# A change to a kernel

A Trainium2 kernel in raw Bass. Each change is traced through the code before it is run; then its result is given, and at the end why.

## The inputs

The reference program's inputs, by name, type and shape:

~~~text
L0_attn_hidden_states: float32 [4, 512, 256]
L0_attn_Wq: float32 [256, 2048]
L0_attn_Wk: float32 [256, 512]
L0_attn_Wv: float32 [256, 512]
L0_attn_Wo: float32 [2048, 256]
L0_ffn_gate_w: float32 [8, 256]
L0_ffn_w_gate: float32 [8, 256, 176]
L0_ffn_w_up: float32 [8, 256, 176]
L0_ffn_w_down: float32 [8, 176, 256]
~~~

## The kernel

This version passes the check below. Parts that the changes do not touch are left out, as marked.

~~~python
from contextlib import ExitStack
import concourse.bass as bass
from concourse import mybir
F32 = mybir.dt.float32
F32R = mybir.dt.float32r
I32 = mybir.dt.int32
BF16 = mybir.dt.bfloat16
ALU = mybir.AluOpType
ACT = mybir.ActivationFunctionType
AX_X = mybir.AxisListType.X
P128 = 128
B, N, HID = 4, 512, 256
H, KV, D = 16, 4, 128
GQ = H // KV
C = N // P128
NG = B * KV
NU = NG * C
KT2 = HID // P128
QKV = GQ * D + 2 * D
# ... lines 20 to 23 left out
E, F = 8, 176
TILES = B * N // P128
TPB = N // P128
PEEL = 7
ROUTE = NG - 8
SETS = ((0, 3 * TPB), (3 * TPB, TILES))
MOST = [b - a for a, b in SETS]
FULL = -(-(2 * P128 * MOST[0] - E * (P128 - 1)) // P128)
SHARED = 2 * MOST[0] + E
NT = (2 * P128 * TILES + E * (P128 - 1)) // P128
SUMMED = (4, 6, 7, 8, 10, 11, 12, 13, 14, 15)
ADDED = tuple(t for t in range(TILES) if t not in SUMMED)
ROW = HID + 2
BODY = slice(0, HID)
GUW = KT2 * 2 * F
DNW = 2 * HID
TAIL = F - P128
# ... lines 41 to 46 stand in the diff
WJOB = QKV
def later(eng, sem, value):
    if isinstance(value, int) and value <= 0:
        return
    eng.wait_ge(sem, value)
def tri(c):
    return c * (c + 1) // 2
def layer_kernel(nc, x_rows, x_cols, wqkv, wo_in, wgu, wdn, gate, rope_cos, rope_sin, cmat, cmask, slot_x, plane, out):
    with ExitStack() as ctx:
        def sb(name, shape, dt):
            return ctx.enter_context(nc.sbuf_tensor(name, shape, dt))
        def pb(name, shape):
            return ctx.enter_context(nc.psum_tensor(name, shape, F32))
# ... lines 60 to 73 stand in the diff
        sin = sb("sin", [P128, C, D], F32)
        gate_w = sb("gate_w", [P128, KT2 * E], F32)
        cm = sb("cm", [P128, 3 * P128 + 2 + MOST[0] + NT + TILES * E + TILES], F32)
# ... lines 77 to 98 left out
        rqT = sb("rqT", [P128, GQ * P128], F32)
        k0T = sb("k0T", [P128, P128], F32)
        rq_hi = sb("rq_hi", [P128, GQ * P128], F32R)
        rq_lo = sb("rq_lo", [P128, GQ * P128], F32R)
# ... lines 103 to 109 left out
        oT_hi = sb("oT_hi", [P128, GQ * P128], F32R)
        oT_lo = sb("oT_lo", [P128, GQ * P128], F32R)
# ... lines 112 to 137 left out
        rk2 = sb("rk2", [P128, TPB * E * E], F32)
# ... lines 139 to 141 left out
        before = sb("before", [P128, TILES * E], F32)
        place = sb("place", [P128, MOST[0] * E + E], F32)
        slot = sb("slot", [P128, MOST[0] * E], F32)
# ... lines 145 to 150 left out
        whole = sb("whole", [P128, E], F32)
        jump = sb("jump", [P128, E], F32)
        rest = sb("rest", [P128, E], F32)
        base128 = sb("base128", [P128, E], F32)
# ... lines 155 to 161 left out
        wts = sb("wts", [P128, 2, TILES], F32)
        nmr = sb("nmr", [P128, TILES], F32)
        prf = pr[:, :, :].rearrange("p a b -> p (a b)")
        wTf = wT[:, :, :].rearrange("p a b -> p (a b)")
        qkvf = qkv[:, :, :].rearrange("p a b -> p (a b)")
# ... lines 167 to 180 stand in the diff
        xs_hi = ring_hi[:, 0:1024].rearrange("p (c k n) -> p c k n", c=C, k=KT2)
        xs_lo = ring_lo[:, 0:1024].rearrange("p (c k n) -> p c k n", c=C, k=KT2)
        S = pb("S", [P128, 4, 512])
        PR = pb("PR", [P128, 1024])
# ... lines 185 to 187 left out
        def total_of(t):
            return sum_banks[SUMMED.index(t) % 8][:, 0:HID] if t in SUMMED else acc[:, t, BODY]
        s_w0 = [sem("s_w0a"), sem("s_w0b")]
        s_wor = sem("s_wor")
        s_sphi, s_splo = sem("s_sphi"), sem("s_splo")
        s_job = [sem("s_job0"), sem("s_job1")]
        s_jhi, s_jlo = sem("s_jhi"), sem("s_jlo")
        s_cst, s_xin, s_tab = (sem(n) for n in ("s_cst", "s_xin", "s_tab"))
        s_xr = [sem("s_xr0"), sem("s_xr1")]
        s_xhs, s_xls = sem("s_xhs"), sem("s_xls")
        s_proj, s_cp, s_mx, s_eq, s_na, s_ea, s_ln = (sem(n) for n in ("s_proj", "s_cp", "s_mx", "s_eq", "s_na", "s_ea", "s_ln"))
        s_re, s_gl, s_rt, s_rp = (sem(n) for n in ("s_re", "s_gl", "s_rt", "s_rp"))
        s_g, s_gc, s_eg, s_qd, s_wf = (sem(n) for n in ("s_g", "s_gc", "s_eg", "s_qd", "s_wf"))
        s_trq, s_trd, s_trk, s_rqT, s_rql, s_qdT, s_kT = (sem(n) for n in ("s_trq", "s_trd", "s_trk", "s_rqT", "s_rql", "s_qdT", "s_kT"))
        s_sc, s_nm, s_exp, s_rl, s_pn = (sem(n) for n in ("s_sc", "s_nm", "s_exp", "s_rl", "s_pn"))
        s_at, s_am, s_pt, s_wta, s_wtd = (sem(n) for n in ("s_at", "s_am", "s_pt", "s_wta", "s_wtd"))
        s_v, s_o, s_kv, s_kvr, s_U, s_oT, s_oTl, s_op, s_acc = (sem(n) for n in ("s_v", "s_o", "s_kv", "s_kvr", "s_U", "s_oT", "s_oTl", "s_op", "s_acc"))
        s_bn, s_ve, s_rs = ([None] + [sem(f"{n}{i}") for i in (1, 2)] for n in ("s_bn", "s_ve", "s_rs"))
# ... lines 206 to 212 stand in the diff
        s_th, s_hT, s_dn, s_yo, s_pad = (sem(n) for n in ("s_th", "s_hT", "s_dn", "s_yo", "s_pad"))
# ... lines 214 to 232 stand in the diff
        TURN_AT = {k + 1: t for k, t in STATS_AT.items()}
        LOGITS_AT = {k + 2: t for k, t in STATS_AT.items()}
        COMPARE_AT = {("late", 9): 0, ("late", 13): 1, ("late", 20): 2}
# ... lines 236 to 250 stand in the diff
            return t[:, bass.ds(e, 1), a:b].rearrange("p o n -> p (o n)")
        def slot_rows(t, q):
            return t[q * P128:(q + 1) * P128, :]
        def taken(eng, t):
            if t in SUMMED:
                eng.wait_ge(s_pc, SUMMED.index(t) + 1)
            elif t >= 0:
                eng.wait_ge(s_cb, ADDED.index(t) + 1)
# ... lines 259 to 283 left out
        def _(sp):
# ... lines 285 to 289 left out
            def load_job(j):
                later(sp, s_jlo, j - 1)
                sp.dma_start(job_stage(j), jobs[j][0]).then_inc(s_job[j % 2], 16)
            load_x(0, 0)
            for i in range(KT2):
                sp.dma_start(prf[:, i * QKV:(i + 1) * QKV], wqkv[:, 0, i * QKV:(i + 1) * QKV]).then_inc(s_w0[i], 16)
            load_x(0, 1)
            sp.dma_start(cos[:, :, :], rope_cos).then_inc(s_cst, 16)
            sp.dma_start(sin[:, :, :], rope_sin).then_inc(s_cst, 16)
            sp.dma_start(cm[:, :], cmat).then_inc(s_cst, 16)
            sp.dma_start(maskb[:, :], cmask).then_inc(s_cst, 16)
            sp.dma_start(wTf, wo_in[:, 0:2048]).then_inc(s_wor, 16)
            sp.wait_ge(s_proj, 1)
# ... lines 303 to 306 left out
            sp.dma_start(acc[:, :, BODY], x_rows.rearrange("(t p) n -> p t n", p=P128)).then_inc(s_xin, 16)
            for j in range(2, n_attn):
                load_job(j)
            sp.dma_start(gate_w[:, :], gate).then_inc(s_gate, 16)
            for c in range(C):
# ... lines 312 to 322 stand in the diff
            def load_slots(q):
                if q == 0:
                    sp.wait_ge(s_sent[0], 16 * 2 * MOST[0])
                    sp.wait_ge(s_v, NU - 2)
                    sp.wait_ge(s_rp, NU - 2)
                    sp.wait_ge(s_gl, NU - 2)
                if q == FULL:
                    sp.wait_ge(s_sent[1], 16 * 2 * MOST[1])
                later(sp, s_tx, q - 3)
                later(sp, s_back, q - 3)
                sp.dma_start(xg[:, q % 4, :], slot_rows(slot_x, q)).then_inc(s_xg[q % 4], 16)
            def load_rows(t):
# ... lines 335 to 342 stand in the diff
                for c in range(C):
                    k = C * (g - ROUTE) + c
# ... lines 345 to 351 left out
            for q in range(3, NT):
                load_slots(q)
            ov = out.rearrange("b (t p) n -> p (b t) n", p=P128)
# ... lines 355 to 364 stand in the diff
            sp.wait_ge(s_last, 1)
            store(TILES - 1, TILES)
            sp.wait_ge(s_out, 16 * 6)
        @block.tensor
        def _(pe):
            def project(g, c, between=None, at=3):
                u = C * g + c
                cc = c % C
                kv = kv_of(g, c)
# ... lines 374 to 379 left out
                steps = [(k, x, w) for k in range(KT2) for x, w in ((xs_hi, w_hi), (xs_hi, w_lo), (xs_lo, w_hi))]
# ... lines 381 to 386 left out
                last.then_inc(s_proj, 1)
# ... lines 388 to 427 left out
            def score(g, c):
# ... lines 429 to 436 left out
                whole, split = ((rqT, k0T),), ((rq_hi, KT_hi), (rq_hi, KT_lo), (rq_lo, KT_hi))
                for h in range(GQ):
                    steps = split if c else whole
# ... lines 440 to 448 left out
            def output(g, c):
# ... lines 450 to 459 stand in the diff
                u = C * g + c
                pe.wait_ge(s_pn, 2 * (u + 1))
                for j in range(c + 1):
                    for h in range(GQ):
                        last = pe.transpose(S[:, j, h * 128:(h + 1) * 128], pr[:, h, j * 128:(j + 1) * 128], ident)
# ... lines 465 to 505 left out
            def step(g, c, first=False, last=False, k=None):
                n1, n2 = not (last and c >= 3), not (last and c >= 2)
# ... lines 508 to 545 left out
            expert = {}
            def turn_x(q):
                if q < 2:
                    pe.wait_ge(s_qdT, NU)
                    pe.wait_ge(s_rql, 3 * NG)
                pe.wait_ge(s_xg[q % 4], 16 * (q // 4 + 1))
                for k in range(KT2):
                    last = pe.transpose(xside(q)[:, k * 128:(k + 1) * 128], xg[:, q % 4, k * 128:(k + 1) * 128], ident)
# ... lines 554 to 568 stand in the diff
                    pe.wait_ge(s_pad, 1)
                pe.wait_ge(s_h, q + 1)
                pe.transpose(S[:, 2 + q % 2, 0:128], hbuf[:, q % 2, 0:128], ident)
# ... lines 572 to 578 stand in the diff
                    last = pe.matmul(OA[:, 0:HID], hT[:, q % 2, k * 128:(k + 1) * 128],
                                     expert_cols(dn_w, expert[q], k * HID, (k + 1) * HID), start=(k == 0), stop=(k == 1))
                last.then_inc(s_dn, 1)
            def sum_up(t):
                i = SUMMED.index(t)
                if i >= 8:
# ... lines 585 to 593 stand in the diff
            pe.wait_ge(s_splo, 2)
            project(0, 1)
# ... lines 596 to 599 left out
            for c in range(C):
                if c == 1:
                    pe.wait_ge(s_splo, 3)
                step(0, c, first=True)
            pe.wait_ge(s_splo, 4)
# ... lines 605 to 607 left out
            pe.wait_ge(s_jlo, n_attn)
# ... lines 609 to 616 left out
            pe.wait_ge(s_acc, NU - 1)
            output(NG - 1, C - 1)
            for q in range(1, NT + 2):
# ... lines 620 to 627 left out
                if q == 2:
                    pe.wait_ge(s_acc, NU)
                    turn_tokens(12, 14, MS)
                if q == 3:
                    pe.wait_ge(s_xe, 13)
                    turn_tokens(14, 16, MS)
# ... lines 634 to 640 stand in the diff
            pe.wait_ge(s_yo, NT)
            for t in SUMMED:
                sum_up(t)
        @block.scalar
        def _(act):
            def o_out(g, c):
                u = C * g + c
                act.wait_ge(s_o, u + 1)
                later(act, s_op, u)
# ... lines 650 to 655 stand in the diff
                n = P128 * (c + 1)
                for h in range(GQ):
                    act.wait_ge(s_nm, 4 * u + 1 + h)
                    nc.scalar.activation(S[:, h, 0:n], S[:, h, 0:n], ACT.Exp, bias=nm[:, h:h + 1], scale=-1.0,
# ... lines 660 to 676 left out
            def copy_out(g, c):
                u = C * g + c
                act.wait_ge(s_proj, u + 1)
                later(act, s_v, u - 3)
                nc.scalar.copy(qkv[:, c % C, :], PR[:, 0:QKV]).then_inc(s_cp, 1)
# ... lines 682 to 716 left out
            def step(g, c, first=False, last=False, k=None):
                n1, n2 = not (last and c >= 3), not (last and c >= 2)
# ... lines 719 to 734 left out
                if first and c:
                    act.wait_ge(s_splo, 3 if c == 1 else 4)
# ... lines 737 to 752 left out
            def tokens_out(p, to, src):
                act.wait_ge(s_xt, p + 1)
                nc.scalar.copy(to, src).then_inc(s_xe, 1)
            def router_exp(n):
                act.wait_ge(s_lx, n + 1)
# ... lines 758 to 764 stand in the diff
            def h_out(q):
                act.wait_ge(s_th, q + 1)
                nc.scalar.copy(hT[:, q % 2, :], S[:, 2 + q % 2, 0:256]).then_inc(s_hT, 1)
            def y_out(q):
                act.wait_ge(s_dn, q + 1)
                later(act, s_y[q % YO], 16 * (q // YO))
                nc.scalar.copy(yo[:, q % YO, :], OA[:, 0:HID]).then_inc(s_yo, 1)
            def norm2(t):
                act.wait_ge(s_nmr, t // 2 + 1)
                nc.scalar.activation(acc[:, t, BODY], total_of(t), ACT.Identity, bias=nmr[:, t:t + 1], scale=rstd[2][:, t:t + 1]).then_inc(s_xo, 1)
            def weigh(t, sets):
                act.wait_ge(s_wt, sets)
                for r in range(2):
                    nc.scalar.activation(diagonal(t, r), ident, ACT.Copy, scale=wts[:, r, t:t + 1]).then_inc(s_dg, 1)
            def deviations(i):
                v, r = (x[:, 2 * i:2 * i + 2] for x in (ve[2], rstd[2]))
                act.wait_ge(s_ve[2], i + 1)
# ... lines 782 to 788 stand in the diff
                nc.scalar.copy(w_hi[:, i * QKV:(i + 1) * QKV], prf[:, i * QKV:(i + 1) * QKV]).then_inc(s_sphi, 1)
# ... lines 790 to 846 left out
        def _(dve):
# ... lines 848 to 908 left out
            def add_output(g, c):
                u = C * g + c
                dve.wait_ge(s_op, u + 1)
                a = acc_tile(g, c)
                nc.vector.scalar_tensor_tensor(out=a, in0=MS[:, 0:HID], scalar=0.5, in1=a, op0=ALU.mult,
                                               op1=ALU.add).then_inc(s_acc, 1)
# ... lines 915 to 920 left out
            def add_gla(g, c):
# ... lines 922 to 925 left out
                nc.vector.tensor_tensor(wT[:, c, :], S[:, c, :], am[:, :], ALU.add).then_inc(s_wtd, 1)
# ... lines 927 to 933 stand in the diff
                later(dve, s_sc, 4 * u)
# ... lines 935 to 941 left out
                nc.vector.tensor_tensor(KT_lo[:, a], MS[:, 0:128], KT_hi[:, a].bitcast(F32), ALU.subtract).then_inc(s_kT, 1)
            def q_low(g, c):
                u = C * g + c
                if c % C:
                    dve.wait_ge(s_rqT, u + 1)
                    nc.vector.tensor_tensor(rq_lo[:, :], PR[:, 0:512], rq_hi[:, :].bitcast(F32), ALU.subtract).then_inc(s_rql, 1)
# ... lines 948 to 953 left out
            def gate_out(g, c):
# ... lines 955 to 957 left out
                nc.vector.scalar_tensor_tensor(out=gl[:, :], in0=qkv[:, c % C, 512:640], scalar=0.0, in1=lnp[:, :],
                                               op0=ALU.min, op1=ALU.subtract).then_inc(s_gl, 1)
            routed = [0]
            def link(ins):
                routed[0] += 1
                ins.then_inc(s_ro, 1)
                dve.wait_ge(s_ro, routed[0])
# ... lines 965 to 983 left out
            def compare(n, count):
                l = lg[:, TPB * n:TPB * (n + 1), :]
                dve.wait_ge(s_lgc, count)
                link(nc.vector.tensor_reduce(small[:, :], l, AX_X, ALU.max))
                later(dve, s_pe, n)
                nc.vector.tensor_tensor(lx[:, :, :], l, small[:, :].rearrange("p (a o) -> p a o", o=1)
                                        .to_broadcast([P128, TPB, E]), ALU.subtract).then_inc(s_lx, 1)
                me = l.rearrange("p a (e o) -> p a e o", o=1).to_broadcast([P128, TPB, E, E])
                you = l.rearrange("p a (o e) -> p a o e", o=1).to_broadcast([P128, TPB, E, E])
                r1, r2 = router_of(n)
                nc.vector.tensor_tensor(r1, you, me, ALU.is_gt).then_inc(s_ro, 1)
                routed[0] += 1
                link(nc.vector.tensor_tensor(r2, you, me, ALU.is_equal))
# ... lines 997 to 1014 left out
            def per_expert(t, n):
                return t.rearrange("p (e o) -> p e o", o=1).to_broadcast([P128, E, n])
# ... lines 1017 to 1051 left out
            def tile_experts(s):
                i, j, n = ((0, FULL, E), (FULL, NT, 3 * E))[s]
                at = (rk2[:, 0:(j - i) * n] if s == 0 else xTB[:, 0:(j - i) * n]).rearrange("p (i e) -> p i e", e=n)
                first = starts[:, :, :].rearrange("p a e -> p (a e)")[:, 0:n]
                link(nc.vector.tensor_tensor(at, numbers[:, i:j].rearrange("p (i o) -> p i o", o=1).to_broadcast([P128, j - i, n]),
                                             first.rearrange("p (o e) -> p o e", o=1).to_broadcast([P128, j - i, n]), ALU.is_ge))
                link(nc.vector.tensor_reduce(tef[:, i:j], at, AX_X, ALU.add))
                if s == 1:
                    for e in (E, 2 * E):
# ... lines 1061 to 1076 stand in the diff
                if r == 0:
                    link(nc.vector.tensor_tensor(prod, one, cm[:, tile_at + 1:tile_at + 1 + E].rearrange("p (o e) -> p o e", o=1)
                                                 .to_broadcast([P128, m, E]), ALU.mult))
                    link(nc.vector.tensor_reduce(acc[:, a:b, ROW - 1], prod, AX_X, ALU.add))
                link(nc.vector.tensor_tensor(prod, one, slot[:, 0:w].rearrange("p (e t) -> p t e", e=E), ALU.mult))
                link(nc.vector.tensor_reduce(slotf[:, r, a:b], prod, AX_X, ALU.add))
                nc.vector.tensor_copy(sloti[:, r, a:b], slotf[:, r, a:b]).then_inc(s_sl, 1)
# ... lines 1084 to 1100 left out
            def step(g, c, first=False, last=False, k=None):
                n1, n2 = not (last and c >= 3), not (last and c >= 2)
# ... lines 1103 to 1127 left out
                if k in LOGITS_AT or k == PREFIX_AT:
                    dve.wait_ge(s_op, C * g + c)
# ... lines 1130 to 1137 left out
                    add_output(g - 1 if c == 0 else g, C - 1 if c == 0 else c - 1)
                if n2 and c:
# ... lines 1140 to 1145 stand in the diff
                    q_low(g, c + 1)
                if c == 0:
# ... lines 1148 to 1157 left out
            def beside(at, k):
# ... lines 1159 to 1162 left out
                if (at, k) in COMPARE_AT:
                    compare(COMPARE_AT[at, k], TPB * (COMPARE_AT[at, k] + 1))
                if (at, k) in RANK_AT:
                    route_rank(RANK_AT[at, k])
                if (at, k) == COUNT_AT:
# ... lines 1168 to 1173 stand in the diff
                    tile_experts(0)
# ... lines 1175 to 1180 stand in the diff
                    dve.wait_ge(s_te, 1 if q == 0 else 2)
                second = backf[:, q % 2:q % 2 + 1]
                nc.vector.tensor_scalar(second, xg[:, q % 4, ROW - 1:ROW], tef[:, q:q + 1], float(B * N),
                                        ALU.not_equal, ALU.mult).then_inc(s_bf, 1)
                dve.wait_ge(s_bf, q + 1)
                nc.vector.scalar_tensor_tensor(out=back[:, q:q + 1], in0=xg[:, q % 4, HID:HID + 1], scalar=NOWHERE, in1=second,
# ... lines 1187 to 1197 stand in the diff
            def finish(t):
                if t in SUMMED:
                    dve.wait_ge(s_pc, SUMMED.index(t) + 1)
# ... lines 1201 to 1205 left out
            def moments2(n, h):
# ... lines 1207 to 1211 left out
                nc.vector.tensor_scalar(ve[2][:, i], mv[2][:, i, 1], EPS, None, ALU.add).then_inc(s_ve[2], 1)
            def shift2(n, h):
# ... lines 1214 to 1217 left out
                nc.vector.scalar_tensor_tensor(out=nmr[:, i], in0=mv[2][:, i, 0], scalar=-1.0, in1=rstd[2][:, i],
                                               op0=ALU.mult, op1=ALU.mult).then_inc(s_nmr, 1)
# ... lines 1220 to 1226 left out
            for i in range(KT2):
                dve.wait_ge(s_sphi, i + 1)
                a = slice(i * QKV, (i + 1) * QKV)
                nc.vector.tensor_tensor(w_lo[:, a], prf[:, a], w_hi[:, a].bitcast(F32), ALU.subtract).then_inc(s_splo, 1)
# ... lines 1231 to 1251 left out
            dve.wait_ge(s_trk, NU)
            nc.vector.memset(hbuf[:, :, F:2 * P128], 0.0).then_inc(s_pad, 1)
            multiply(0)
            way_back(0)
            moments(14)
# ... lines 1257 to 1262 stand in the diff
                if q == 1:
                    moments(15)
                    left_over()
                if q == 2:
# ... lines 1267 to 1285 stand in the diff
            for t in range(4, 3 * TPB):
                finish(t)
# ... lines 1288 to 1299 left out
            nc.vector.tensor_scalar(acc[:, TILES - 1, BODY], total_of(TILES - 1), mv[2][:, TILES - 1, 0:1], rstd[2][:, TILES - 1:TILES], ALU.subtract, ALU.mult).then_inc(s_last, 1)
        @block.gpsimd
        def _(pool):
# ... lines 1303 to 1341 left out
            def x_split(g, c):
                u = C * g + c
                hi, lo, raw = xs_hi[:, c % C, :, :], xs_lo[:, c % C, :, :], xraw[:, c % 2, :, :]
                nc.gpsimd.tensor_scalar(hi, raw, 1.0, 0.0, ALU.mult, ALU.add).then_inc(s_xhs, 1)
                pool.wait_ge(s_xhs, x_tile(g, c) + 1)
                nc.gpsimd.tensor_tensor(lo, raw, hi.bitcast(F32), ALU.subtract).then_inc(s_xls, 1)
            def split(j):
                hi, lo = jobs[j][1:]
                pool.wait_ge(s_jhi, j + 1)
                nc.gpsimd.tensor_tensor(lo, job_stage(j), hi.bitcast(F32), ALU.subtract).then_inc(s_jlo, 1)
            def step(g, c, first=False, last=False, k=None):
# ... lines 1353 to 1360 left out
                    rotate(g, c + 2)
# ... lines 1362 to 1370 stand in the diff
                    for t in range(*SEND_AT[k]):
                        for r in range(2):
# ... lines 1373 to 1378 stand in the diff
                nc.gpsimd.tensor_tensor(rstd[1][:, i], ve[1][:, i], neghalf[:, i], ALU.pow).then_inc(s_rs[1], 1)
                pool.wait_ge(s_rs[1], t + 1)
                nc.gpsimd.tensor_scalar(acc[:, t, BODY], acc[:, t, BODY], mv[1][:, t % TPB, 0:1], rstd[1][:, i],
                                        ALU.subtract, ALU.mult).then_inc(s_x1a, 1)
            def send(t, r):
                s = 0 if t < SETS[0][1] else 1
                if t == SETS[s][0]:
                    pool.wait_ge(s_sl, 2 * s + r + 1)
                if t == SETS[s][0] and r == 0:
                    pool.wait_ge(s_zf, 64)
                    pool.wait_ge(s_mark, 1)
                    pool.wait_ge(s_x1a, SETS[s][1])
                nc.gpsimd.indirect_dma_start(slot_x, bass.IndirectOffsetOnAxis(ap=sloti[:, r, t:t + 1], axis=0),
                                             acc[:, t, :], None).then_inc(s_sent[s], 16)
# ... lines 1393 to 1414 left out
            nc.gpsimd.tensor_copy(acc[:, :, HID], marks).then_inc(s_mark, 1)
# ... lines 1416 to 1418 left out
            for g in range(PEEL, NG):
                for c in range(C):
                    step(g, c, last=g == NG - 1, k=route_step(g, c))
# ... lines 1422 to 1431 stand in the diff
    import concourse.bacc as bacc
    from concourse.bass_utils import run_bass_kernel_spmd
    x = np.ascontiguousarray(L0_attn_hidden_states).reshape(B * N, HID)
# ... lines 1435 to 1438 left out
    wo = np.asarray(L0_attn_Wo).reshape(H, D, HID).transpose(1, 0, 2)
    def per_expert(w):
        return np.asarray(w).reshape(E, KT2, P128, F)
    wgu = np.concatenate([per_expert(L0_ffn_w_gate), per_expert(L0_ffn_w_up)], axis=3).transpose(2, 0, 1, 3)
    wdn = np.zeros((E, 2 * P128, HID), np.float32)
    wdn[:, 0:F] = np.asarray(L0_ffn_w_down)
    wdn = wdn.reshape(E, 2, P128, HID).transpose(2, 0, 1, 3)
# ... lines 1446 to 1473 left out
    plane = nc.dram_tensor("plane", (2 * B * N, HID), F32).ap()
# ... lines 1475 to 1477 left out
~~~

## The check

Each version is built for the chip and then run in the instruction-level simulator with its race detector on. The run must end, and the outputs must be finite and agree with the reference within bounds. A version can fail by a data race, a semaphore race, a deadlock, NaN or inf, wrong values, a read of memory that it has not written, or a refusal by the build. The simulator fills memory that was never written with NaN and refuses most reads of bytes that still belong to an earlier tile. The race detector takes semaphore waits and drains, with what follows from them, as order. Queue order serves between TensorE's matmuls and transposes, except in the row-tile case below; on another engine it does not order a compute instruction's write after an earlier compute instruction's read, whatever the distance. It also counts as data races, when nothing orders them, two engines on one PSUM bank and 32-partition quadrant, reads included; two matmuls from different row tiles of one tiling mode into one bank and quadrant; and two Pool instructions in which different Q7 cores both read or both write the same 16 partitions, the cores being counted from each operand's start partition. A wait on an engine's compute instruction covers its earlier compute instructions. Most reads of SBUF or PSUM bytes last written under another tensor's name are refused, padding included.

## Change 1, to the kernel above

~~~diff
--- before.py
+++ after.py
@@ -41,6 +41,7 @@
 NEG = -1.0e30
 FAR = 3.0e38
 YO = 5
+YG = 12
 NOWHERE = 8192.0
 POOL_FROM = 1
 HEAD = KV
@@ -60,14 +61,15 @@
         def sem(name):
             return ctx.enter_context(nc.semaphore(name))
         with nc.sbuf_tensor("w_hi", [P128, KV * KT2 * QKV], F32R) as w_hi, \
-                nc.sbuf_tensor("w_lo", [P128, KV * KT2 * QKV], F32R) as w_lo:
+                nc.sbuf_tensor("w_lo", [P128, KV * KT2 * QKV], F32R) as w_lo, \
+                nc.sbuf_tensor("wo", [P128, KV * 2 * GQ * HID], F32R) as wo:
             pass
-        gu_w = sb("gu_w", [P128, E, GUW], F32)
+        gu_hi = sb("gu_hi", [P128, E, GUW], F32R)
         spare = sb("spare", [P128, KV * KT2 * QKV - E * GUW], F32)
+        gu_lo = sb("gu_lo", [P128, E, GUW], F32R)
+        spare2 = sb("spare2", [P128, KV * KT2 * QKV - E * GUW], F32)
         dn_w = sb("dn_w", [P128, E, DNW], F32)
-        spare2 = sb("spare2", [P128, KV * KT2 * QKV - E * DNW], F32)
-        wo_hi = sb("wo_hi", [P128, H * HID], F32R)
-        wo_lo = sb("wo_lo", [P128, H * HID], F32R)
+        spare3 = sb("spare3", [P128, KV * 2 * GQ * HID - E * DNW], F32)
         stage = sb("stage", [P128, 2, WJOB], F32)
         acc = sb("acc", [P128, TILES, ROW], F32)
         cos = sb("cos", [P128, C, D], F32)
@@ -167,14 +169,17 @@
         eqkf = eqk[:, :, :].rearrange("p a b -> p (a b)")
         rpf = rp[:, :, :].rearrange("p a b -> p (a b)")
         xg = qkvf[:, 0:4 * ROW].rearrange("p (a n) -> p a n", a=4)
-        xT = rqT[:, :].rearrange("p (a n) -> p a n", a=2)
+        xT_hi = rq_hi[:, :].rearrange("p (a n) -> p a n", a=2)
+        xT_lo = rq_lo[:, :].rearrange("p (a n) -> p a n", a=2)
         sg = qd[:, :, 0:F]
         hbuf = rp[:, :, 0:2 * P128]
         hT = am[:, :].rearrange("p (a n) -> p a n", a=2)
         yo = eqkf[:, 0:YO * HID].rearrange("p (a n) -> p a n", a=YO)
-        yg = prf.rearrange("p (a r n) -> p a r n", a=4, r=2)
         xTB = qdT[:, :, :].rearrange("p a b -> p (a b)")
         numbers = cm[:, tile_at:tile_at + NT]
+        more = wo[:, H * HID:2 * H * HID].bitcast(F32)
+        yg = [(prf[:, i * 512:(i + 1) * 512] if i < 4 else more[:, (i - 4) * 512:(i - 3) * 512]).rearrange("p (r n) -> p r n", r=2)
+              for i in range(YG)]
         def diagonal(t, r):
             i = 2 * SUMMED.index(t) + r
             return wTf[:, i * P128:(i + 1) * P128] if i < 16 else xTB[:, (i - 16) * P128:(i - 15) * P128]
@@ -206,7 +211,7 @@
         s_x1a, s_gate = sem("s_x1a"), sem("s_gate")
         s_ro, s_xt, s_xe, s_lgm, s_lgc, s_lx, s_pe = (sem(n) for n in ("s_ro", "s_xt", "s_xe", "s_lgm", "s_lgc", "s_lx", "s_pe"))
         s_pick, s_pf, s_pfc, s_te, s_sl, s_wt = (sem(n) for n in ("s_pick", "s_pf", "s_pfc", "s_te", "s_sl", "s_wt"))
-        s_zf, s_guw, s_dnw = (sem(n) for n in ("s_zf", "s_guw", "s_dnw"))
+        s_zf, s_xl, s_dnw = (sem(n) for n in ("s_zf", "s_xl", "s_dnw"))
         s_sent = [sem("s_sent0"), sem("s_sent1")]
         s_xg = [sem(f"s_xg{i}") for i in range(4)]
         s_tx, s_xT, s_gu, s_sg, s_h = (sem(n) for n in ("s_tx", "s_xT", "s_gu", "s_sg", "s_h"))
@@ -214,19 +219,27 @@
         s_y = [sem(f"s_y{i}") for i in range(YO)]
         s_mark, s_back, s_bf = sem("s_mark"), sem("s_back"), sem("s_bf")
         s_last, s_rc, s_dg, s_pc = (sem(n) for n in ("s_last", "s_rc", "s_dg", "s_pc"))
-        s_yg = [sem(f"s_yg{i}") for i in range(4)]
+        s_yg = [sem(f"s_yg{i}") for i in range(YG)]
         s_us = sem("s_us")
         s_c0, s_cb, s_nmr, s_xo, s_out = (sem(n) for n in ("s_c0", "s_cb", "s_nmr", "s_xo", "s_out"))
         wv_hi = w_hi[:, :].rearrange("p (v n) -> p v n", v=KV)
         wv_lo = w_lo[:, :].rearrange("p (v n) -> p v n", v=KV)
         def proj_jobs(v):
             return [(wqkv[:, v, a:a + WJOB], wv_hi[:, v, a:a + WJOB], wv_lo[:, v, a:a + WJOB]) for a in (0, WJOB)]
-        wo_jobs = [(wo_in[:, a:b], wo_hi[:, a:b], wo_lo[:, a:b]) for a, b in
-                   ((a, min(a + WJOB, H * HID)) for a in range(H * HID // 2, H * HID, WJOB))]
+        def wo_half(s, a, b):
+            v = a // (GQ * HID)
+            at = (2 * v + s) * GQ * HID - v * GQ * HID
+            return wo[:, at + a:at + b]
+        wo_jobs = [(wo_in[:, a:a + 512], wo_half(0, a, a + 512), wo_half(1, a, a + 512)) for a in range(H * HID // 2, H * HID, 512)]
         jobs = proj_jobs(1) + proj_jobs(2) + wo_jobs[0:2] + proj_jobs(3) + wo_jobs[2:]
         n_attn = len(jobs)
+        jobs += [(wgu[:, e, :], gu_hi[:, e, :], gu_lo[:, e, :]) for e in range(E)]
+        SPLIT_AT = {18: 0, 19: 1, 22: 2, 23: 3, 26: 4, 27: 5, 30: 6, 31: 7}
         def jobs_of(g, c):
             u = C * g + c
+            k = u - C * ROUTE
+            if k in SPLIT_AT:
+                return (n_attn + SPLIT_AT[k],)
             return () if u == 1 else (0, 1) if u == 0 else (u,) if u < n_attn else ()
         PROJ_NEEDS = {0: 2, 1: 4, 2: 8}
         STATS_AT = {1: 0, 2: 1, 3: 2, 5: 3, 6: 4, 7: 5, 9: 6, 10: 7, 14: 8, 15: 9, 17: 10, 18: 11}
@@ -236,15 +249,15 @@
         RANK_AT = {("late", 10): 0, ("late", 14): 1, ("late", 21): 2}
         EXP_AT = {10: 0, 14: 1, 22: 2}
         COUNT_AT, PREFIX_AT, BASES_AT = ("mid", 22), 23, ("late", 23)
-        SLOTS_AT, EXPERTS_AT = {("late", 23): 0, ("late", 24): 1}, ("late", 26)
-        SEND_AT = {25: (0, 2), 26: (2, 4), 27: (4, 7), 29: (7, 9), 30: (9, 12)}
+        SUMS_AT, SLOTS_AT, EXPERTS_AT = ("late", 24), {("late", 24): 0, ("late", 25): 1}, ("late", 26)
+        SEND_AT = {25: (0, 2), 26: (2, 4), 27: (4, 6), 29: (6, 8), 30: (8, 11), 31: (11, 12)}
         LATE_STATS = {30: 12, 31: 13}
         def route_step(g, c):
             return C * (g - ROUTE) + c if g >= ROUTE else None
         def job_stage(j):
             return stage[:, j % 2, 0:jobs[j][0].shape[1]]
-        GU_IN = {18: (0, 2), 22: (2, 4), 26: (4, 6), 30: (6, 8)}
-        DN_IN = {18: (0, 3), 22: (3, 6), 26: (6, 8)}
+        GU_IN = {16: (0, 2), 20: (2, 4), 24: (4, 6), 28: (6, 8)}
+        DN_IN = 26
         def last_kv(e, width):
             return min((width * (e + 1) - 1) // (KT2 * QKV), KV - 1)
         def expert_cols(t, e, a, b):
@@ -312,11 +325,10 @@
                 load_x(KV - 1, c + 4)
             def load_experts(k):
                 for e in range(*GU_IN.get(k, (0, 0))):
-                    sp.wait_ge(s_proj, C * (NG - KV + last_kv(e, GUW) + 1))
-                    sp.dma_start(gu_w[:, e, :], wgu[:, e, :]).then_inc(s_guw, 16)
-                for e in range(*DN_IN.get(k, (0, 0))):
-                    sp.wait_ge(s_proj, C * (NG - KV + last_kv(e, DNW) + 1))
-                    sp.dma_start(dn_w[:, e, :], wdn[:, e, :]).then_inc(s_dnw, 16)
+                    load_job(n_attn + e)
+                if k == DN_IN:
+                    sp.wait_ge(s_op, C * (NG - 2))
+                    sp.dma_start(dn_w[:, :, :], wdn).then_inc(s_dnw, 16)
             def clear_slots(a, b):
                 sp.dma_start(slot_x.rearrange("(n p) d -> p n d", p=P128)[:, a:b, :],
                              zero[:, :].rearrange("p (o n) -> p o n", o=1).to_broadcast([P128, b - a, ROW])).then_inc(s_zf, 16)
@@ -335,8 +347,10 @@
                 if t == 0 or t == SETS[1][0]:
                     for i in range(YO):
                         sp.wait_ge(s_y[i], stored(SHARED if t == 0 else NT, i))
-                taken(sp, t - 4)
-                sp.dma_start(yg[:, t % 4, :, :], plane.rearrange("(r m) n -> m r n", r=2)[t * P128:(t + 1) * P128]).then_inc(s_yg[t % 4], 16)
+                if t == 4:
+                    sp.wait_ge(s_op, NU)
+                taken(sp, t - YG)
+                sp.dma_start(yg[t % YG], plane.rearrange("(r m) n -> m r n", r=2)[t * P128:(t + 1) * P128]).then_inc(s_yg[t % YG], 16)
             sp.wait_ge(s_tab, 2)
             clears = [(i * NT // 4, (i + 1) * NT // 4) for i in range(4)]
             for g in range(PEEL, NG):
@@ -355,10 +369,9 @@
             def store(a, b):
                 sp.dma_start(ov[:, a:b, :], acc[:, a:b, BODY]).then_inc(s_out, 16)
             for t in range(TILES):
-                if t == 3 * TPB:
-                    sp.wait_ge(s_xo, TPB)
-                    store(0, TPB)
                 load_rows(t)
+            sp.wait_ge(s_xo, TPB)
+            store(0, TPB)
             for a, b in ((TPB, 2 * TPB), (2 * TPB, 3 * TPB), (3 * TPB, 3 * TPB + 2), (3 * TPB + 2, TILES - 1)):
                 sp.wait_ge(s_xo, b)
                 store(a, b)
@@ -450,10 +463,10 @@
                 u = C * g + c
                 kv = kv_of(g, c)
                 pe.wait_ge(s_oTl, u + 1)
-                steps = [(h, o, w) for h in range(GQ) for o, w in ((oT_hi, wo_hi), (oT_hi, wo_lo), (oT_lo, wo_hi))]
-                for i, (h, o, w) in enumerate(steps):
-                    a = (kv * GQ + h) * HID
-                    r = w[:, a:a + HID] if isinstance(a, int) else w[:, bass.ds(a, HID)]
+                steps = [(h, o, s) for h in range(GQ) for o, s in ((oT_hi, 0), (oT_hi, 1), (oT_lo, 0))]
+                for i, (h, o, s) in enumerate(steps):
+                    a = kv * 2 * GQ * HID + (s * GQ + h) * HID
+                    r = wo[:, a:a + HID] if isinstance(a, int) else wo[:, bass.ds(a, HID)]
                     last = pe.matmul(MS[:, 0:HID], o[:, h * 128:(h + 1) * 128], r, start=(i == 0), stop=(i == len(steps) - 1))
                 last.then_inc(s_op, 1)
             def turn_weights(g, c):
@@ -554,15 +567,16 @@
                 last.then_inc(s_tx, 1)
             def gate_up(q):
                 if q == 0:
-                    pe.wait_ge(s_guw, 16 * E)
+                    pe.wait_ge(s_jlo, n_attn + E)
                     pe.wait_ge(s_te, 1)
                 if q == FULL:
                     pe.wait_ge(s_te, 2)
                 expert[q] = pe.value_load(te[0:1, q:q + 1], min_val=0, max_val=E - 1)
-                pe.wait_ge(s_xT, q + 1)
-                for k in range(KT2):
-                    last = pe.matmul(S[:, q % 2, 0:2 * F], xT[:, q % 2, k * 128:(k + 1) * 128],
-                                     expert_cols(gu_w, expert[q], k * 2 * F, (k + 1) * 2 * F), start=(k == 0), stop=(k == KT2 - 1))
+                pe.wait_ge(s_xl, q + 1)
+                steps = [(k, x, w) for k in range(KT2) for x, w in ((xT_hi, gu_hi), (xT_hi, gu_lo), (xT_lo, gu_hi))]
+                for i, (k, x, w) in enumerate(steps):
+                    last = pe.matmul(S[:, q % 2, 0:2 * F], x[:, q % 2, k * 128:(k + 1) * 128],
+                                     expert_cols(w, expert[q], k * 2 * F, (k + 1) * 2 * F), start=(i == 0), stop=(i == len(steps) - 1))
                 last.then_inc(s_gu, 1)
             def turn_h(q):
                 if q == 0:
@@ -572,7 +586,7 @@
                 pe.transpose(S[:, 2 + q % 2, 128:256], hbuf[:, q % 2, 128:256], ident).then_inc(s_th, 1)
             def down(q):
                 if q == 0:
-                    pe.wait_ge(s_dnw, 16 * E)
+                    pe.wait_ge(s_dnw, 16)
                     pe.wait_ge(s_oTl, NU)
                 pe.wait_ge(s_hT, q + 1)
                 for k in range(2):
@@ -585,9 +599,9 @@
                     pe.wait_ge(s_xo, SUMMED[i - 8] + 1)
                 pe.matmul(total_of(t), ident, acc[:, t, BODY], start=True, stop=False)
                 pe.wait_ge(s_dg, 2 * (i + 1))
-                pe.wait_ge(s_yg[t % 4], 16 * (t // 4 + 1))
-                pe.matmul(total_of(t), diagonal(t, 0), yg[:, t % 4, 0, :], start=False, stop=False)
-                pe.matmul(total_of(t), diagonal(t, 1), yg[:, t % 4, 1, :], start=False, stop=True).then_inc(s_pc, 1)
+                pe.wait_ge(s_yg[t % YG], 16 * (t // YG + 1))
+                pe.matmul(total_of(t), diagonal(t, 0), yg[t % YG][:, 0, :], start=False, stop=False)
+                pe.matmul(total_of(t), diagonal(t, 1), yg[t % YG][:, 1, :], start=False, stop=True).then_inc(s_pc, 1)
             pe.wait_ge(s_tab, 1)
             keep_warm(11)
             project_whole()
@@ -634,7 +648,7 @@
                 if q == 4:
                     pe.wait_ge(s_xe, 14)
                     logits(xTB, TPB, MS[:, 0:32])
-                if q == 7:
+                if q == 6:
                     pe.wait_ge(s_lgc, 13)
                     prefix(1, MS[:, 64:128])
             pe.wait_ge(s_pfc, 2)
@@ -650,6 +664,8 @@
                 nc.scalar.copy(oT_hi[:, :], OA[:, :]).then_inc(s_oT, 1)
             def job_high(j):
                 act.wait_ge(s_job[j % 2], 16 * (j // 2 + 1))
+                if j >= n_attn:
+                    act.wait_ge(s_proj, C * (NG - KV + last_kv(j - n_attn, GUW) + 1))
                 nc.scalar.copy(jobs[j][1], job_stage(j)).then_inc(s_jhi, 1)
             def exps(g, c):
                 u = C * g + c
@@ -758,7 +774,7 @@
                 nc.scalar.activation(pe_[:, TPB * n:TPB * (n + 1), :], lx[:, :, :], ACT.Exp).then_inc(s_pe, 1)
             def x_out(q):
                 act.wait_ge(s_tx, q + 1)
-                nc.scalar.copy(xT[:, q % 2, :], PR[:, (q % 2) * 512:(q % 2) * 512 + 256]).then_inc(s_xT, 1)
+                nc.scalar.copy(xT_hi[:, q % 2, :], PR[:, (q % 2) * 512:(q % 2) * 512 + 256]).then_inc(s_xT, 1)
             def silu(q):
                 act.wait_ge(s_gu, q + 1)
                 nc.scalar.activation(sg[:, q % 2, :], S[:, q % 2, 0:F], ACT.Silu).then_inc(s_sg, 1)
@@ -782,7 +798,7 @@
                 nc.scalar.activation(r, v, ACT.Sqrt).then_inc(s_rs[2], 1)
             def wo_high(i):
                 a = slice(i * 1024, (i + 1) * 1024)
-                nc.scalar.copy(wo_hi[:, a], wTf[:, a]).then_inc(s_sphi, 1)
+                nc.scalar.copy(wo_half(0, a.start, a.stop), wTf[:, a]).then_inc(s_sphi, 1)
             act.preload_act_table_set("natural_log_exp_and_others")
             for i in range(KT2):
                 act.wait_ge(s_w0[i], 16)
@@ -927,7 +943,7 @@
             def wo_low(i):
                 dve.wait_ge(s_sphi, i + 3)
                 a = slice(i * 1024, (i + 1) * 1024)
-                nc.vector.tensor_tensor(wo_lo[:, a], wTf[:, a], wo_hi[:, a].bitcast(F32), ALU.subtract).then_inc(s_splo, 1)
+                nc.vector.tensor_tensor(wo_half(1, a.start, a.stop), wTf[:, a], wo_half(0, a.start, a.stop).bitcast(F32), ALU.subtract).then_inc(s_splo, 1)
             def k_out(g, c):
                 u = C * g + c
                 dve.wait_ge(s_trk, u + 1)
@@ -1061,16 +1077,18 @@
                         link(nc.vector.scalar_tensor_tensor(out=tef[:, i:j], in0=at[:, :, e], scalar=float(-E), in1=tef[:, i:j],
                                                             op0=ALU.mult, op1=ALU.add))
                 nc.vector.tensor_scalar(te[:, i:j], tef[:, i:j], -1.0, None, ALU.add).then_inc(s_te, 1)
+            def slot_sums(s):
+                m = MOST[s]
+                w = m * E
+                slot3, place3, over3 = (t[:, 0:w].rearrange("p (e t) -> p e t", e=E) for t in (slot, place, rk2))
+                link(nc.vector.tensor_tensor(over3, place3, per_expert(whole[:, :], m), ALU.is_gt))
+                link(nc.vector.tensor_tensor(over3, over3, per_expert(jump[:, :], m), ALU.mult))
+                link(nc.vector.tensor_tensor(slot3, place3, per_expert(base128[:, :], m), ALU.add))
+                link(nc.vector.tensor_tensor(slot[:, 0:w], slot[:, 0:w], rk2[:, 0:w], ALU.add))
             def slots(s, r):
                 a, b = SETS[s]
                 m = MOST[s]
                 w = m * E
-                if r == 0:
-                    slot3, place3, over3 = (t[:, 0:w].rearrange("p (e t) -> p e t", e=E) for t in (slot, place, rk2))
-                    link(nc.vector.tensor_tensor(over3, place3, per_expert(whole[:, :], m), ALU.is_gt))
-                    link(nc.vector.tensor_tensor(over3, over3, per_expert(jump[:, :], m), ALU.mult))
-                    link(nc.vector.tensor_tensor(slot3, place3, per_expert(base128[:, :], m), ALU.add))
-                    link(nc.vector.tensor_tensor(slot[:, 0:w], slot[:, 0:w], rk2[:, 0:w], ALU.add))
                 one = onehot[:, r, 0:w].rearrange("p (t e) -> p t e", e=E)
                 prod = part[:, 0:w].rearrange("p (t e) -> p t e", e=E)
                 link(nc.vector.tensor_scalar(one, rank[:, a:b, :], float(r), None, ALU.is_equal))
@@ -1140,6 +1158,9 @@
                     prepare(g, c + 2)
                 if first and c in (0, 2):
                     dve.wait_ge(s_splo, 4 if c else 3)
+                if not n1:
+                    x_low(0)
+                    x_low(1)
                 add_gla(g, c)
                 if n1:
                     k_out(g, c + 1)
@@ -1168,6 +1189,8 @@
                     count_before(0)
                 if (at, k) == BASES_AT:
                     full_pages()
+                if (at, k) == SUMS_AT:
+                    slot_sums(0)
                 if (at, k) in SLOTS_AT:
                     slots(0, SLOTS_AT[at, k])
                 if (at, k) == EXPERTS_AT:
@@ -1175,6 +1198,10 @@
             def multiply(q):
                 dve.wait_ge(s_sg, q + 1)
                 nc.vector.tensor_tensor(hbuf[:, q % 2, 0:F], sg[:, q % 2, :], S[:, q % 2, F:2 * F], ALU.mult).then_inc(s_h, 1)
+            def x_low(q):
+                dve.wait_ge(s_xT, q + 1)
+                nc.vector.tensor_tensor(xT_lo[:, q % 2, :], PR[:, (q % 2) * 512:(q % 2) * 512 + 256],
+                                        xT_hi[:, q % 2, :].bitcast(F32), ALU.subtract).then_inc(s_xl, 1)
             def way_back(q):
                 dve.wait_ge(s_xg[q % 4], 16 * (q // 4 + 1))
                 if q == 0 or q == FULL:
@@ -1187,11 +1214,11 @@
                                                op0=ALU.add, op1=ALU.add).then_inc(s_back, 1)
             def combine(t):
                 a = acc[:, t, BODY]
-                dve.wait_ge(s_yg[t % 4], 16 * (t // 4 + 1))
-                nc.vector.scalar_tensor_tensor(out=a, in0=yg[:, t % 4, 0, :], scalar=wts[:, 0, t:t + 1], in1=a, op0=ALU.mult,
+                dve.wait_ge(s_yg[t % YG], 16 * (t // YG + 1))
+                nc.vector.scalar_tensor_tensor(out=a, in0=yg[t % YG][:, 0, :], scalar=wts[:, 0, t:t + 1], in1=a, op0=ALU.mult,
                                                op1=ALU.add).then_inc(s_c0, 1)
                 dve.wait_ge(s_c0, ADDED.index(t) + 1)
-                nc.vector.scalar_tensor_tensor(out=a, in0=yg[:, t % 4, 1, :], scalar=wts[:, 1, t:t + 1], in1=a, op0=ALU.mult,
+                nc.vector.scalar_tensor_tensor(out=a, in0=yg[t % YG][:, 1, :], scalar=wts[:, 1, t:t + 1], in1=a, op0=ALU.mult,
                                                op1=ALU.add).then_inc(s_cb, 1)
                 dve.wait_ge(s_cb, ADDED.index(t) + 1)
                 norm_stats(2, t)
@@ -1257,6 +1284,8 @@
             add_output(NG - 1, C - 1)
             dve.wait_ge(s_acc, NU)
             for q in range(1, NT + 2):
+                if q + 1 < NT:
+                    x_low(q + 1)
                 if q < NT:
                     multiply(q)
                     way_back(q)
@@ -1267,19 +1296,19 @@
                     route_weigh(0)
                 if q == 4:
                     logits_in(3 * TPB, TILES, MS[:, 0:TPB * E], 13)
+                    compare(3, 13)
                 if q == 5:
-                    compare(3, 13)
-                if q == 6:
                     route_rank(3)
                     count_before(1)
-                if q == 7:
+                if q == 6:
                     prefix_in(1, MS[:, 64:128])
                     more_pages()
-                if q == 8:
+                if q == 7:
                     second_bases()
-                if q in (9, 10):
-                    slots(1, q - 9)
-                if q == 11:
+                    slot_sums(1)
+                if q in (8, 9):
+                    slots(1, q - 8)
+                if q == 10:
                     tile_experts(1)
                 if q >= NT - 2:
                     finish(q - (NT - 2))
@@ -1362,9 +1391,6 @@
                 if renews(g):
                     x_wait(g, c + 4)
                     x_split(g, c + 4)
-                if isinstance(g, int):
-                    for j in jobs_of(g, c):
-                        split(j)
                 if k in STATS_AT:
                     norm1(STATS_AT[k])
                 if k in SEND_AT:
@@ -1373,6 +1399,9 @@
                             send(t, r)
                 if k in LATE_STATS:
                     norm1(LATE_STATS[k])
+                if isinstance(g, int):
+                    for j in jobs_of(g, c):
+                        split(j)
             def norm1(t):
                 i = slice(t % TPB, t % TPB + 1)
                 pool.wait_ge(s_ve[1], t + 1)
@@ -1422,10 +1451,11 @@
             norm1(14)
             norm1(15)
             for q in range(NT):
+                if q == 7:
+                    for r in range(2):
+                        for t in range(3 * TPB, TILES):
+                            send(t, r)
                 send_back(q)
-                if 7 <= q < 11:
-                    for i in range(2):
-                        send(3 * TPB + 2 * (q - 7) % TPB + i, (q - 7) // 2)
 def kernel(L0_attn_hidden_states, L0_attn_Wq, L0_attn_Wk, L0_attn_Wv, L0_attn_Wo, L0_ffn_gate_w, L0_ffn_w_gate,
            L0_ffn_w_up, L0_ffn_w_down):
     import numpy as np
~~~

### Trace

1. The diff in order.
- `YG = 12`; `wo` joins the closed `with`; `gu_hi`, `gu_lo`, `dn_w` and the spares lie over `w_hi`, `w_lo`, `wo`.
- `xT` in `rqT` becomes `xT_hi`/`xT_lo` in `rq_hi`/`rq_lo`. `yg` becomes 12 slots, 4 in `prf` and 8 in `more`.
- `s_guw` becomes `s_xl`; `s_yg` grows to 12.
- `wo_half`, 512-wide wo jobs, 8 expert jobs, `SPLIT_AT`; the slot, send and load schedules move.
- SP: experts through `load_job`, one `dn_w` load, new `load_rows` waits, later `store(0, TPB)`.
- PE: `output` indexing, six-matmul `gate_up`, `s_dnw` 16, `yg` lists, `prefix(1)` at q=6.
- ACT: `job_high` waits for `s_proj`; `x_out` and `wo_high` get new targets.
- DVE: `x_low`, `slot_sums`, set 1 routing one trip earlier.
- Pool: splits after sends; all set 1 sends before `send_back(7)`.

2. Layout. `w_hi` and `w_lo` have 4·2·768 = 6144 words each, `wo` 4·2·4·256 = 8192. Over them lie 5632+512, 5632+512 and 4096+4096. The ends coincide, so `dn_w` is `wo[0:4096]` and `spare3` is `wo[4096:8192]`. The old total was 12288+8192 words, the same, so space does not grow.

3. `wo_half`. a=0: offset 0. a=1024: v=1, at=1024, so 2048. a=2048: v=2, at=2048, so 4096; with s=1, 5120. a=3072: v=3, so 6144. `output` reads `kv*2048 + (s*4+h)*256`: kv=2, s=1, h=0 gives 5120. Writer and reader agree. The four wo jobs of 512 columns make `n_attn` 10. kv 2 needs jobs 4 and 5, kv 3 needs 8 and 9; `PROJ_NEEDS` still names jobs 0 to 7 correctly. Job 9 is split at u=9, step (2,1). PE's `pe.wait_ge(s_jlo, n_attn)` has its exact place left out; it lies after the group 0 steps, and output of kv 3 starts only at u=12.

4. Expert jobs on `stage`. Job 10 waits `s_jlo` 9, job 12 (k=20) waits 11 (split k=18), job 17 (k=28) waits 16 (split k=27). Each earlier split comes in an earlier step. Job 10 is the sixth load on `s_job[0]`, and `16 * (j // 2 + 1)` is 96. The width 704 fits 768.

5. Does `gu_hi` overwrite weights still in use? `last_kv(e, 704)` gives 0,0,1,1,2,2,3,3, so `job_high` waits `s_proj` 52, 56, 60, 64 at k=18, 22, 26, 30. At k=30, step (15,2), the two-step look-ahead implied by `n2` has (15,3) projected in step (15,1). Pool's `gu_lo` waits `s_jhi`, which follows the same wait. PE reads under the names `gu_hi` and `gu_lo` after `s_jlo` 18. Closed.

6. `dn_w` over `wo` of kv 0 and 1: `sp.wait_ge(s_op, C * (NG - 2))` is 56, all of groups 0 to 13; groups 14 and 15 are kv 2 and 3 in `wo[4096:8192]`. One DMA, 16 on `s_dnw`. Then `yg` slots 4 to 11 overwrite that half under the name `wo`, after `s_op` NU at t=4. PE and DVE read them under `wo` also, so no name refusal arises. They are float32 views, legal beside float32 operands.

7. `yg` reuse. t=12 takes slot 0 after `taken(0)`, `s_cb` 1; t=15 takes slot 3 after `taken(3)`, `s_cb` 4. A reader of t=12 waits 32 on `s_yg[0]`, and the second load starts after the first reader's wait. Does moving `store(0, TPB)` deadlock? The loads need only `s_y`, `s_op`, `s_cb`, none fed by that store. Six stores still give 96.

8. `x_low`. The read of `PR[(q%2)*512...]` is a new DVE access to a bank that ACT reads and PE writes. `dve.wait_ge(s_xT, q + 1)` puts it after ACT's copy. `turn_x(q+2)` rewrites that bank after `gate_up(q)`, if PE keeps the staged order (the loop lines are left out), and `gate_up(q)` waits `s_xl` q+1. Overwriting `xT_hi`/`xT_lo` slots follows `s_tx`, later on PE than the previous `gate_up` of that slot. The Trainium skill says a VectorE instruction may take one tensor input from PSUM; this has one.

9. First use of `rq_hi` as `xT_hi`: could `score(15,3)` still be reading it? `x_out(0)` waits `s_tx`; `turn_x` waits `s_rql` 3·NG, which says (15,3)'s `rq_lo` is written, not read. Whether the score precedes `turn_x` in PE's queue is in left-out lines. In an ordinary step `rq_hi` of c+1 likewise overwrites that of c, behind PE's next transposes, and `turn_x` takes that place. The printed lines show no fault.

10. Does `x_low(1)` in DVE's step (15,3) hang? It needs xg 0 and 1, so `s_sent[0]` 384, with `send(11)` at k=31. On Pool, `send(11)` follows `norm1(12)` and `split(16)` of k=30, which need only steps up to (15,2). `norm1(13)` and `split(17)` come after the sends, so they hold back nothing that `x_low` needs. `gate_up(0)` waits `s_jlo` 18 and so `split(17)`; DVE reaches moments(13) from PE's step (15,3) work. In the loop, `x_low(q+1)` precedes `multiply(q)`; it needs `turn_x(q+1)`. The printed DVE stages `multiply(q)` with PE's loop to NT+1 = 40, which fits `turn_h(q-1)`, so no cycle is shown.

11. Slots. At late 24 `slot_sums(0)` comes before `slots(0,0)`, after `full_pages` at late 23; `slots(0,1)` is at late 25. Pool at k=25 waits `s_sl` 2 for t=0, r=1, and DVE's late 25 needs no later Pool work. `rk2` is next used at late 26 by `tile_experts(0)`, after linked readers.

12. Set 1. Logits and compare at q=4, rank and count at 5, prefix at 6 on PE and DVE alike, sums at 7, slots at 8 and 9. Pool before `send_back(7)` waits `s_sl` 4, set at DVE q=9. Only `y_out(12)` needs `send_back(7)` (`s_y[2]` 32), a later trip, so no cycle. `load_slots(17)` needs `s_sent[1]` 128, met by eight sends. `slot_sums(1)` directly follows `second_bases`, whose body is left out; the visible chain style links each result.

13. Forecast. No certain fault appears in the printed lines. The riskiest new access is `x_low` on `PR` and `rq_lo` in step (15,3); `dve.wait_ge(s_xT, q + 1)` and `pe.wait_ge(s_xl, q + 1)` close it. The residual risk is an order in left-out lines, a hang or a race there. A pass is expected.

Verdict before the run: it passes the check (chance of passing: 72 in 100).

### Result

The version passed the check. It also gave the right result on a Trainium2 chip.

## Why change 1 passed

A near version deadlocked:

~~~text
DeadlockException: Deadlock detected!
simulate(): machine quiescent with 28 timeline(s) still parked — deadlock:
  core 0 I-10611: parked on SemWait { wait: SyncWait { sync_type: semaphore, id: 190, ant_name: Some("s_gu"), wait_mode: sem_ge_imm, wait_value: Some(3), wait_reg: None }, receive_overhead_ns: 8 }
  core 0 I-14907: parked on SemWait { wait: SyncWait { sync_type: semaphore, id: 191, ant_name: Some("s_sg"), wait_mode: sem_ge_imm, wait_value: Some(3), wait_reg: None }, receive_overhead_ns: 7 }
[cut]
~~~

From that version to this one (the hunks that bear on the fault; 13 others are left out):

~~~diff
--- before.py
+++ after.py
@@ -1277,4 +1285,6 @@
             dve.wait_ge(s_acc, NU)
             for q in range(1, NT + 2):
+                if q + 1 < NT:
+                    x_low(q + 1)
                 if q < NT:
                     multiply(q)
~~~

The most breakable place is the new count on `s_xl`. In this change `gate_up(q)` waits `pe.wait_ge(s_xl, q + 1)`, and only `x_low` appears as its incrementer. `x_low(0)` and `x_low(1)` sit under `if not n1:`, which gives 2. The loop adds `if q + 1 < NT: x_low(q + 1)`. NT is (4096 + 1016) // 128 = 39, so q = 1 to 37 gives `x_low(2)` to `x_low(38)`: 37 more, 39 in all, one per `gate_up`. The call also stands before `multiply(q)`, so `gate_up(q + 1)` does not depend on a later DVE trip.

The near version lacks those two loop lines, and its `s_xl` stops at 2. `gate_up(2)` then never passes its wait for 3, so `s_gu` stays at 2. That fits the first entry printed, parked on `s_gu` 3, which is the wait of `silu(2)`. It also fits the second, parked on `s_sg` 3, which is the wait of `multiply(2)`. The printed part does not show PE's own entry on `s_xl`, so that link comes from the code. The deciding rule is plain counting from the code: a wait for a value that no remaining increment can reach never ends.

The trace in hindsight. The forecast was right. Step 10 decided it: it places `x_low(q+1)` before `multiply(q)` and finds no cycle. It never sums the increments of `s_xl` against the last `gate_up`, which is what the near version fails on.

Step 12 is false in "Only `y_out(12)` needs `send_back(7)`": `load_rows(0)` also waits on every `s_y[i]` for `stored(SHARED, i)`, with SHARED = 32. That wait comes later, so the conclusion stands.

Steps 3, 8, 9 and 12 leaned on left-out lines: PE's job wait, the staged PE loop, the place of the last score, and the body of `second_bases`. The pass shows no hang or race there in the checked run.

To carry over. When a consumer's wait moves to a new semaphore that a second engine must raise once per trip, sum the increments from the calls before the loop and inside it, and compare them with the last value waited for. Check too that each call precedes that engine's own wait on the result.
